# A change to a kernel

A Trainium2 kernel in raw Bass. Each change is traced through the code before it is run; then its result is given, and at the end why.

## The inputs

From the reference program:

~~~python
kernel_name = 'mk_prb_d1_jaxref_r8_855086'
_drawn_inputs = setup_inputs
def setup_inputs(seed: int=0):
    np.random.seed(seed)
    _w = jnp.asarray
    def _L0_attn_setup():
        import jax, jax.numpy as jnp
        import numpy as np
        DIM = 128
        NUM_HEADS = 16
        key = jax.random.key(seed)
        k_x, k_qw, k_qb, k_pw, k_pb = jax.random.split(key, 5)
        x = jax.random.normal(k_x, (2, 256, DIM), dtype=jnp.float32)
        s = 1.0 / np.sqrt(DIM)
        qkv_w = jax.random.uniform(k_qw, (3 * DIM, DIM), minval=-s, maxval=s, dtype=jnp.float32)
        qkv_b = jax.random.uniform(k_qb, (3 * DIM,), minval=-s, maxval=s, dtype=jnp.float32)
        proj_w = jax.random.uniform(k_pw, (DIM, DIM), minval=-s, maxval=s, dtype=jnp.float32)
        proj_b = jax.random.uniform(k_pb, (DIM,), minval=-s, maxval=s, dtype=jnp.float32)
        return {'x': x, 'qkv_w': qkv_w, 'qkv_b': qkv_b, 'proj_w': proj_w, 'proj_b': proj_b}
    _L0_attn_in = _L0_attn_setup()
    def _L0_ffn_setup():
        import jax, jax.numpy as jnp
        import numpy as np
        B, T, D, H, E, TOPK = (2, 256, 128, 512, 8, 2)
        def sq_relu(x):
            return jnp.square(jax.nn.relu(x))
        key = jax.random.key(seed)
        ks = jax.random.split(key, 6)
        s = 0.02
        return {'x': jax.random.normal(ks[0], (B, T, D), dtype=jnp.float32), 'W_router': jax.random.normal(ks[1], (D, E), dtype=jnp.float32) * s, 'W_up': jax.random.normal(ks[2], (E, D, H), dtype=jnp.float32) * s, 'W_down': jax.random.normal(ks[3], (E, H, D), dtype=jnp.float32) * s, 'W_sh_up': jax.random.normal(ks[4], (D, H), dtype=jnp.float32) * s, 'W_sh_down': jax.random.normal(ks[5], (H, D), dtype=jnp.float32) * s}
    _L0_ffn_in = _L0_ffn_setup()
    _d = {'L0_attn_x': _L0_attn_in['x'], 'L0_attn_qkv_w': _L0_attn_in['qkv_w'], 'L0_attn_qkv_b': _L0_attn_in['qkv_b'], 'L0_attn_proj_w': _L0_attn_in['proj_w'], 'L0_attn_proj_b': _L0_attn_in['proj_b'], 'L0_ffn_W_router': _L0_ffn_in['W_router'], 'L0_ffn_W_up': _L0_ffn_in['W_up'], 'L0_ffn_W_down': _L0_ffn_in['W_down'], 'L0_ffn_W_sh_up': _L0_ffn_in['W_sh_up'], 'L0_ffn_W_sh_down': _L0_ffn_in['W_sh_down']}
    _x0 = _d['L0_attn_x']
    _d['L0_attn_x'] = jax.random.normal(jax.random.fold_in(jax.random.key(seed), 1), (16, 256, 128), dtype=_x0.dtype)
    del _x0
    return _d
def setup_inputs(seed=0):
    import zlib
    import numpy as np
    out = dict(_drawn_inputs(seed))
    spreads = {}
    factors = {'L0_ffn_W_router': 3.229, 'L0_ffn_W_up': 3.105, 'L0_ffn_W_down': 2.84}
    for name, (base, spread) in spreads.items():
        noise = np.random.default_rng([zlib.crc32(name.encode()), seed]).standard_normal(out[name].shape)
        drawn = base * np.exp(spread * noise) if base else spread * noise
        out[name] = jnp.asarray(drawn.astype(out[name].dtype))
    for name, factor in factors.items():
        out[name] = (out[name] * factor).astype(out[name].dtype)
    return out
~~~

## The kernel

This version passes the check below. Parts that the changes do not touch are left out, as marked.

~~~python
from contextlib import ExitStack
import concourse.bass as bass
from concourse import mybir
F32 = mybir.dt.float32
F32R = mybir.dt.float32r
I32 = mybir.dt.int32
ALU = mybir.AluOpType
ACT = mybir.ActivationFunctionType
AX_X = mybir.AxisListType.X
P = 128
B, T, D = 16, 256, 128
NH, HD = 16, 8
QUADS, LANES = 4, 4
TT = T // P
TILES = B * TT
E, H = 8, 512
# ... lines 17 to 21 left out
VW = 32
ONE = 2 * HD
CHUNK = 4
CHUNKS = TILES // CHUNK
# ... lines 26 to 29 left out
PAIRS = TILES + E - 1
NT = 2 * PAIRS
LATE = FFNS - 4
# ... lines 33 to 38 stand in the diff
SHARE = (2, 1, 1, 1, 1, 1, 1, 1)
# ... lines 40 to 46 stand in the diff
            return ctx.enter_context(nc.sbuf_tensor(name, shape, dt))
        def bank(name, n=1):
            return ctx.enter_context(nc.psum_tensor(name, [P, 512 * n], F32))
        def sem(name):
            return ctx.enter_context(nc.semaphore(name))
        X = sb("X", [P, TILES, D])
        xT_hi = sb("xT_hi", [P, B * T], F32R)
        xT_lo = sb("xT_lo", [P, B * T], F32R)
        up_hi = sb("up_hi", [P, H], F32R)
        up_lo = sb("up_lo", [P, H], F32R)
        block_w = sb("block_w", [P, 4, H])
        block_hi = sb("block_hi", [P, 2, H], F32R)
        block_lo = sb("block_lo", [P, 2, H], F32R)
        block_relu = sb("block_relu", [P, 2, 2 * T])
        down_w = sb("down_w", [P, FFNS, HC, D])
        w_hi = sb("w_hi", [P, E + 3 * D], F32R)
        w_lo = sb("w_lo", [P, E + 3 * D], F32R)
        wv_hi, wv_lo = (w[:, E:E + D] for w in (w_hi, w_lo))
# ... lines 65 to 67 left out
        ident = sb("ident", [P, P])
        bias = sb("bias", [P, 2])
        bias_rows = sb("bias_rows", [P, 2 * D])
# ... lines 71 to 81 left out
        place_of = sb("place_of", [P, 2, TILES], I32)
        pair_hi = sb("pair_hi", [P, 2, P], F32R)
        pair_lo = sb("pair_lo", [P, 2, P], F32R)
# ... lines 85 to 92 stand in the diff
        k_bands = sb("k_bands", [P, BANDS, QUADS, T], F32R)
        v_ones = sb("v_ones", [P, 2, TT, NH * VW])
        probs = sb("probs", [P, 4, 1024])
        maxes = sb("maxes", [P, 2, TT, LANES, 2])
        max_rows = sb("max_rows", [8, 2, T], F32R)
        out_raw = sb("out_raw", [P, 2, T])
        recips = sb("recips", [P, 2, 2 * TT * LANES])
        attn = sb("attn", [P, TT, D])
# ... lines 101 to 116 stand in the diff
            return down_w[:, LATE:].rearrange("p e c d -> p (e c d)")[:, k * w:k * w + w].rearrange("p (t e) -> p t e", e=E)
        sbank = bank("sbank", 2)
        tbank = bank("tbank", 2)
        obank = bank("obank")
        pbank = bank("pbank")
        wbank = bank("wbank")
        fbank = bank("fbank")
        s_half = [sbank[:, 512 * k:512 * k + 512] for k in range(2)]
        t_half = [tbank[:, 512 * k:512 * k + 512] for k in range(2)]
        tokens_loaded = [sem(f"tokens_loaded{c}") for c in range(5)]
# ... lines 127 to 136 left out
        v_ones_set = sem("v_ones_set")
# ... lines 138 to 141 left out
        bias_in_bank = sem("bias_in_bank")
        bias_ready = sem("bias_ready")
        variances_ready = sem("variances_ready")
        roots_ready = sem("roots_ready")
        rstd_ready = sem("rstd_ready")
# ... lines 147 to 149 left out
        pooled_ready = sem("pooled_ready")
        chunk_turned = sem("chunk_turned")
# ... lines 152 to 157 stand in the diff
        expert_starts_ready = sem("expert_starts_ready")
        selectors_ready = sem("selectors_ready")
        same_ready = sem("same_ready")
        later_ready = sem("later_ready")
        tile_sums_done = sem("tile_sums_done")
        tile_sums_kept = sem("tile_sums_kept")
        counts_kept = sem("counts_kept")
        chosen_ready = sem("chosen_ready")
# ... lines 166 to 183 left out
        resid_biased = sem("resid_biased")
        qk_projected = sem("qk_projected")
# ... lines 186 to 192 stand in the diff
        relu_ready = sem("relu_ready")
        hidden0_ready = sem("hidden0_ready")
# ... lines 195 to 204 left out
        values_done = sem("values_done")
# ... lines 206 to 214 left out
        def wait(eng, s, n):
            if n > 0:
                eng.wait_ge(s, n)
# ... lines 218 to 239 left out
        def _(sp):
            xv = x.rearrange("b (t p) d -> p (b t) d", p=P)
            ov = out.rearrange("b (t p) d -> p (b t) d", p=P)
            def tokens(k, t0, t1):
                sp.dma_start(X[:, t0:t1, :], xv[:, t0:t1, :]).then_inc(tokens_loaded[k], 16)
            tokens(0, 0, 4)
            for k, (dst, src) in enumerate(((wst[:], wqkvT), (rows[0:1, 0:384], bqkv), (rows[0:1, 384:512], bproj),
                                            (wrouter[:], w_router))):
                sp.dma_start(dst, src).then_inc(weights_loaded[k], 16)
# ... lines 249 to 255 left out
            for n in range(2):
                for q in range(LANES):
                    for g in range(2):
                        to = 64 * n + 16 * q + HD * g
# ... lines 260 to 283 left out
            def store(c):
                sp.wait_ge(batch_final, c + 1)
                sp.dma_start(ov[:, c * TT:c * TT + TT, :], X[:, c * TT:c * TT + TT, :]).then_inc(stored, 16)
            def body(b):
# ... lines 288 to 291 left out
                if has_maxima(b):
                    maxima(b + 1, 0)
                    wait(sp, batch_added, b)
# ... lines 295 to 304 left out
            def routed():
                sp.wait_ge(scattered[0], 16 * TILES)
                sp.wait_ge(scattered[1], 16 * TILES)
                def load(q, slot):
                    rows_ = slots[bass.ds(q * 2 * P, 2 * P), :].rearrange("(k p) d -> p k d", p=P)
                    sp.dma_start(xs[slot], rows_).then_inc(pair_loaded[slot], 16)
                def load_next(q, slot):
                    sp.wait_ge(pair_turned, q + 1)
                    load(q + 4, slot)
                    sp.wait_ge(block_lo_ready, q + 1)
                    load_w(q + 4, slot)
                def store_result(q, r):
                    sp.wait_ge(result_ready, q + 1)
                    rows_ = results[bass.ds(q * 2 * P, 2 * P), :].rearrange("(k p) d -> p k d", p=P)
                    sp.dma_start(rows_, ys[:, 2 * r:2 * r + 2, :]).then_inc(result_stored[r], 16)
                for q in range(4):
                    if q == 2:
                        sp.wait_ge(batch_projected, ROUTED_AT)
# ... lines 323 to 335 left out
            for b in ITERATIONS:
                body(b)
                if b in (1, 2, 4, 5):
                    if b == 4:
                        sp.wait_ge(places_ready, 2)
# ... lines 341 to 346 stand in the diff
                    routed()
            for c in range(len(FINAL), B):
                store(c)
            sp.wait_ge(stored, 16 * B)
        @block.gpsimd
        def _(pool):
            nc.gpsimd.memset(ident[:], 0.0).then_inc(ident_ready, 1)
            pool.wait_ge(ident_ready, 1)
            nc.gpsimd.affine_select(out=ident[:], in_=ident[:], compare_op=ALU.not_equal, fill=1.0, base=0,
                                    pattern=[[-1, P]], channel_multiplier=1).then_inc(ident_ready, 1)
            nc.gpsimd.memset(k_bands[:].bitcast(F32), 1.0).then_inc(bands_set, 1)
            nc.gpsimd.memset(v_ones[:], 0.0).then_inc(v_ones_set, 1)
# ... lines 359 to 367 stand in the diff
                nc.gpsimd.iota(block_index[:], pattern=[[1, PAIRS]], base=0, channel_multiplier=0,
                               allow_small_or_imprecise_dtypes=True).then_inc(selectors_ready, 1)
            def add_bias(b):
                pool.wait_ge(resid_loaded[b % 2], 16 * (b // 2 + 1))
                x2 = resid[:, b % 2, :].rearrange("p (t d) -> p t d", t=TT)
                nc.gpsimd.tensor_tensor(x2, x2, bias_rows[:, D:].unsqueeze(1).to_broadcast([P, TT, D]),
                                        ALU.add).then_inc(resid_biased, 1)
# ... lines 375 to 398 left out
            for h in range(2):
# ... lines 400 to 410 stand in the diff
                                                  ALU.subtract, ALU.mult)
# ... lines 412 to 417 left out
            def place():
# ... lines 419 to 421 left out
                for k in range(2):
                    link(nc.gpsimd.tensor_tensor(work, spot, table(1 + k), ALU.mult))
                    link(nc.gpsimd.tensor_tensor(halves[:, :, 0:4], work[:, :, 0:4], work[:, :, 4:8], ALU.add))
                    link(nc.gpsimd.tensor_tensor(halves[:, :, 4:6], halves[:, :, 0:2], halves[:, :, 2:4], ALU.add))
# ... lines 426 to 432 stand in the diff
                    add_bias(b)
# ... lines 434 to 436 left out
                if b == ROUTED_AT + 1:
# ... lines 438 to 443 stand in the diff
                        if FIRST <= (b, j) < (ROUTED_AT + 1, 0) and sent < 2 * TILES:
# ... lines 445 to 456 left out
        def _(act):
            def high_part(c):
                act.wait_ge(chunk_turned, c + 1)
                nc.scalar.activation(xT_hi[:, 512 * c:512 * c + 512], t_half[c % 2], ACT.Copy).then_inc(xT_hi_ready, 1)
            def roots(k, t0, t1):
                act.wait_ge(variances_ready, k)
                nc.scalar.activation(norms[:, 1, t0:t1], norms[:, 0, t0:t1], ACT.Sqrt).then_inc(roots_ready, 1)
            def standardise(c):
                for t in range(CHUNK * c, CHUNK * c + CHUNK):
                    ins = nc.scalar.activation(X[:, t, :], X[:, t, :], ACT.Identity, bias=norms[:, 2, t:t + 1],
                                               scale=norms[:, 1, t:t + 1])
                ins.then_inc(scaled_ready, 1)
            def prepare(c):
                if c == 1:
                    roots(2, CHUNK, 3 * CHUNK)
                    act.wait_ge(rstd_ready, 2)
# ... lines 473 to 482 stand in the diff
            act.wait_ge(bias_ready, 1)
            def after(b):
                if b == -2:
# ... lines 486 to 489 left out
                    act.dma_start(dst[:, 0:4 * some].rearrange("p (n w) -> p n w", w=some),
                                  src.unsqueeze(1).to_broadcast([P, 4, some])).then_inc(slots_zeroed, 16)
# ... lines 492 to 506 stand in the diff
                for qk in range(2):
                    ins = nc.scalar.activation(part_hi[:, c % 2, qk, :], pbank[:, qk * T:qk * T + T], ACT.Identity,
                                               bias=bias[:, qk:qk + 1])
                ins.then_inc(qk_hi_ready, 1)
            def keep_output(c, n):
                act.wait_ge(values_done, c * QUADS + 2 * n + 2)
                wait(act, out_turned, 2 * (c - 1) + n + 1)
                nc.scalar.activation(out_raw[:, n], obank[:, n * T:n * T + T], ACT.Copy).then_inc(out_kept, 1)
            def keep_maxima(c, n):
                act.wait_ge(maxes_turned, 2 * c + n + 1)
                wait(act, maxes_placed[n], 16 * c)
                a = T * (1 - n)
                nc.scalar.activation(max_rows[:, n, :], wbank[0:8, a:a + T], ACT.Copy).then_inc(max_rows_ready, 1)
            def keep_attn_T(c, with_maxima):
# ... lines 521 to 523 left out
                wait(act, batch_projected, c)
                nc.scalar.activation(attn_T[:], wbank[:, 0:T], ACT.Copy).then_inc(attn_T_ready, 1)
            def relu(c, n):
                act.wait_ge(up_done, 2 * c + n + 1)
                if n == 0:
                    wait(act, hidden1_ready, c)
                else:
                    act.wait_ge(hidden0_ready, c + 1)
                nc.scalar.activation(relu_T[:], fbank[:], ACT.Relu).then_inc(relu_ready, 1)
# ... lines 533 to 536 left out
            def square(c):
                act.wait_ge(relu_ready, 2 * c + 1)
                wait(act, batch_projected, c)
                nc.scalar.activation(hidden_T[:, 0:2, :].rearrange("p c m -> p (c m)"), relu_T[:], ACT.Square).then_inc(hidden0_ready, 1)
            def body(b):
                F, A, N, Q = has_end(b), has_values(b), has_maxima(b), has_projections(b)
                for j in range(SLOTS):
                    if A:
                        act.wait_ge(scores_T_done, b * SLOTS + j + 1)
                        wait(act, values_done, b * QUADS + j // 2 - 1)
                        nc.scalar.activation(probs[:, j % 4, :], tbank[:], ACT.Exp, scale=SCALE).then_inc(exps_ready, 1)
# ... lines 548 to 562 left out
                    if j == 4 and F:
                        keep_attn_T(b - 1, N)
                    if j == 4 and N:
# ... lines 566 to 571 stand in the diff
                    act.wait_ge(s, n)
            def step(p, i, c):
                if has(p + 1):
                    act.wait_ge(block_w_loaded[(c + 1) % 4], i * 16 + ((c + 1) // 4 + 1) * 16)
                    wait_any(block_up_done, p * 2)
                    nc.scalar.activation(block_hi[:, (c + 1) % 2, :], block_w[:, (c + 1) % 4, :], ACT.Copy).then_inc(block_hi_ready, 1)
                if has(p):
                    for k in range(2):
                        act.wait_ge(block_up_done, p * 2 + (k + 1))
                        wait_any(block_squared, p * 2 + (k - 1))
                        nc.scalar.activation(block_relu[:, k, :], (t_half, (wbank[:], fbank[:]))[c % 2][k], ACT.Relu).then_inc(block_relu_ready, 1)
                if has(p + 1):
                    act.wait_ge(pair_turned, p + 2)
                    nc.scalar.activation(pair_hi[:].rearrange("p k d -> p (k d)"), s_half[0][:, 0:2 * P],
                                         ACT.Copy).then_inc(pair_hi_ready, 1)
                if has(p - 1):
# ... lines 588 to 590 left out
                    nc.scalar.activation(ys[:, 2 * r:2 * r + 2, :].rearrange("p k d -> p (k d)"), pbank[:, 0:2 * D],
                                         ACT.Copy).then_inc(result_ready, 1)
            for b in ITERATIONS:
# ... lines 594 to 599 stand in the diff
            chain = [0]
            def link(ins):
# ... lines 602 to 604 left out
            def statistics(t0, t1):
                for t in range(t0, t1):
                    nc.vector.bn_stats(stats[:, t, :], X[:, t, :]).then_inc(dve_link, 1)
                chain[0] += t1 - t0
                dve.wait_ge(dve_link, chain[0])
                for t in range(t0, t1):
                    nc.vector.bn_aggr(mean_var[:, t, :], stats[:, t, :]).then_inc(dve_link, 1)
                chain[0] += t1 - t0
                dve.wait_ge(dve_link, chain[0])
                nc.vector.tensor_scalar(norms[:, 0, t0:t1], mean_var[:, t0:t1, 1], EPS, None, ALU.add).then_inc(variances_ready, 1)
            def inverse_roots(k, t0, t1):
                dve.wait_ge(roots_ready, k)
                v, y, z, w = (norms[:, n, t0:t1] for n in range(4))
                link(nc.vector.reciprocal(z, y))
                link(nc.vector.tensor_tensor(w, z, z, ALU.mult))
                link(nc.vector.tensor_tensor(w, w, v, ALU.mult))
                link(nc.vector.tensor_scalar(w, w, -0.5, 1.5, ALU.mult, ALU.add))
                link(nc.vector.tensor_tensor(y, w, z, ALU.mult))
                nc.vector.scalar_tensor_tensor(out=z, in0=mean_var[:, t0:t1, 0], scalar=-1.0, in1=y, op0=ALU.mult,
                                               op1=ALU.mult).then_inc(rstd_ready, 1)
                dve.wait_ge(rstd_ready, k)
# ... lines 626 to 630 left out
            def low_part(c):
                dve.wait_ge(xT_hi_ready, c + 1)
                cols = slice(512 * c, 512 * c + 512)
                nc.vector.tensor_tensor(xT_lo[:, cols], t_half[c % 2], xT_hi[:, cols].bitcast(F32),
                                        ALU.subtract).then_inc(xT_lo_ready, 1)
# ... lines 636 to 648 stand in the diff
            statistics(0, CHUNK)
            for k in range(1, 3):
# ... lines 651 to 668 left out
            nc.vector.tensor_copy(bias_rows[:], wbank[:, 128:384]).then_inc(bias_ready, 1)
# ... lines 670 to 673 left out
            nc.vector.tensor_tensor(w_lo[:, 0:E], wrouter[:], w_hi[:, 0:E].bitcast(F32), ALU.subtract).then_inc(wrouter_split, 1)
            dve.wait_ge(ident_ready, 2)
            nc.vector.tensor_reduce(same[:], ident[:].rearrange("p (k e) -> p e k", e=E), AX_X, ALU.add).then_inc(same_ready, 1)
            dve.wait_ge(tokens_loaded[1], 16)
# ... lines 678 to 682 left out
            def choose(j):
# ... lines 684 to 689 left out
                def first(k):
                    link(nc.vector.tensor_reduce(chosen_rows[:, 2, :], work, AX_X, ALU.max))
                    link(nc.vector.tensor_tensor(table(1 + k), work, bc(chosen_rows[:, 2, :]), ALU.is_equal))
# ... lines 693 to 699 stand in the diff
                if j == 2:
                    best(0, p)
                if j == 3:
                    first(0)
                if j == 4:
                    link(nc.vector.scalar_tensor_tensor(out=rest, in0=table(1), scalar=-2.0, in1=p, op0=ALU.mult, op1=ALU.add))
                if j == 5:
# ... lines 707 to 713 stand in the diff
                    link(nc.vector.tensor_scalar(chosen_rows[:, 2, :], chosen_rows[:, 2, :], 1e-6, None, ALU.add))
                    link(nc.vector.reciprocal(chosen_rows[:, 3, :], chosen_rows[:, 2, :]))
                    for k in range(2):
                        link(nc.vector.tensor_tensor(chosen_rows[:, k, :], chosen_rows[:, k, :], chosen_rows[:, 3, :], ALU.mult))
            def place(j):
# ... lines 719 to 726 left out
                if j == 1:
# ... lines 728 to 731 left out
                    nc.vector.tensor_scalar(tile_counts[:, 4, 1:E], ends[:, 0:E - 1], float(2 * P), None, ALU.mult).then_inc(expert_starts_ready, 1)
# ... lines 733 to 739 left out
                if j == 4:
                    nc.vector.tensor_scalar(block_down[:], block_expert[:], 1.0, float(H), ALU.add, ALU.mult).then_inc(block_expert_ready, 1)
                    nc.vector.tensor_scalar(block_up[:], block_expert[:], float(P), None, ALU.mult).then_inc(block_expert_ready, 1)
            def low_qk(c):
# ... lines 744 to 748 left out
                ins.then_inc(qk_lo_ready, 1)
            def row_maxima(c, j):
                g, pair = j // 2, j % 2
                dve.wait_ge(scores_done, c * SLOTS + j + 1)
                wait(dve, maxes_turned, 2 * (c - 1) + g // 2 + 1)
# ... lines 754 to 756 left out
            def hidden1(c):
                dve.wait_ge(relu_ready, 2 * c + 2)
                wait(dve, batch_projected, c)
                nc.vector.tensor_tensor(hidden_T[:, 2:4, :].rearrange("p c m -> p (c m)"), relu_T[:], relu_T[:],
                                        ALU.mult).then_inc(hidden1_ready, 1)
            def last_squares(n):
# ... lines 763 to 775 stand in the diff
                m = wbank[:, 0:TT * P].rearrange("p (t q c) -> p t q c", t=TT, q=LANES)
                nc.vector.reciprocal(recips[:, n, :].rearrange("p (t q g) -> p t q g", t=TT, q=LANES), m[:, :, :, ONE::HD]).then_inc(recips_ready, 1)
# ... lines 778 to 785 left out
            def add_batch(c):
# ... lines 787 to 790 left out
                if c < B - 1:
                    nc.vector.tensor_tensor(early[:, c, :] if c < EARLY else Xf[:, c * TT * D:(c + 1) * TT * D], fbank[:, 0:T],
                                            resid[:, c % 2, :], ALU.add).then_inc(batch_added, 1)
                else:
                    nc.vector.tensor_tensor(X[:, c * TT:c * TT + TT, :], sbank[:].rearrange("p (t w) -> p t w", t=TT)[:, :, 0:D],
                                            resid[:, c % 2, :].rearrange("p (t d) -> p t d", t=TT), ALU.add).then_inc(batch_added, 1)
            def first_expert(c):
                dve.wait_ge(batch_added, c + 1)
                dve.wait_ge(rows_gathered[c % 2], (c // 2 + 1) * 64)
                for t in range(TT):
                    o = X[:, c * TT + t, :]
                    nc.vector.scalar_tensor_tensor(out=o, in0=gathered[:, c % 2, t, :], scalar=chosen_rows[:, 0, c * TT + t:c * TT + t + 1],
                                                   in1=early[:, c, t * D:t * D + D] if c < EARLY else o, op0=ALU.mult, op1=ALU.add).then_inc(first_expert_added, 1)
            def second_expert(c):
                dve.wait_ge(first_expert_added, (c + 1) * TT)
                for t in range(TT):
                    o = X[:, c * TT + t, :]
                    ins = nc.vector.scalar_tensor_tensor(out=o, in0=gathered[:, c % 2, TT + t, :], scalar=chosen_rows[:, 1, c * TT + t:c * TT + t + 1],
                                                         in1=o, op0=ALU.mult, op1=ALU.add)
                ins.then_inc(batch_final, 1)
            def body(b):
                F, A, N, Q = has_end(b), has_values(b), has_maxima(b), has_projections(b)
# ... lines 813 to 818 stand in the diff
                        place(PLACE[b, j])
                    if N:
# ... lines 821 to 829 left out
                    if j in (1, 2) and b == B - 1:
# ... lines 831 to 838 stand in the diff
                        add_batch(b - 1)
# ... lines 840 to 842 left out
            def step(p, i, c):
# ... lines 844 to 847 left out
                if has(p):
                    for k in range(2):
# ... lines 850 to 852 left out
                        nc.vector.tensor_tensor(hr[:, c % 2, 2 * k:2 * k + 2, :].rearrange("p c m -> p (c m)"), block_relu[:, k, :],
                                                block_relu[:, k, :], ALU.mult).then_inc(block_squared, 1)
# ... lines 855 to 869 left out
        def _(pe):
            def three(o, lh, ll, rh, rl):
                nc.tensor.matmul(o, lh, rl, start=True, stop=False)
                nc.tensor.matmul(o, ll, rh, start=False, stop=False)
                return nc.tensor.matmul(o, lh, rh, start=False, stop=True)
            def transposed(c):
# ... lines 876 to 879 left out
                else:
                    pe.wait_ge(pooled_ready, c + 1 - (CHUNKS - POOLED))
                wait(pe, xT_lo_ready, c - 1)
                for t in range(CHUNK):
                    ins = nc.tensor.transpose(t_half[c % 2][:, t * P:t * P + P], X[:, CHUNK * c + t, :], ident[:])
                ins.then_inc(chunk_turned, 1)
# ... lines 886 to 898 stand in the diff
            for qk in range(2):
                a = 1024 + D * qk
                nc.tensor.matmul(wbank[:, qk:qk + 1], rows[0:1, a:a + D], rows[0:1, 512:513], start=True, stop=True)
            nc.tensor.matmul(wbank[:, 128:384], rows[0:1, 512:640], rows[0:1, 256:512],
                             start=True, stop=True).then_inc(bias_in_bank, 1)
            fill(6)
# ... lines 905 to 946 stand in the diff
                    if c == 0:
                        pe.wait_ge(counts_kept, 1)
# ... lines 949 to 964 left out
            def last_up(n):
                pe.wait_ge(maxes_ready, B * SLOTS)
# ... lines 967 to 975 left out
            def last_project():
                pe.wait_ge(attn_T_ready, B)
# ... lines 978 to 991 left out
            def turn_attn(c):
                pe.wait_ge(attn_ready, 2 * c + 2)
                for t in range(TT):
                    ins = nc.tensor.transpose(wbank[:, t * P:t * P + P], attn[:, t, :], ident[:])
                ins.then_inc(attn_turned, 1)
            def values(c, g):
# ... lines 998 to 1003 stand in the diff
                for kt in range(TT):
                    for q in range(LANES):
                        e = probs[:, (2 * g + 1 - q // 2) % 4, (2 * (q % 2) + kt) * T:(2 * (q % 2) + kt + 1) * T]
# ... lines 1007 to 1009 left out
                ins.then_inc(values_done, 1)
            def scores(b, j):
                N, A = has_maxima(b), has_values(b)
                g, pair = j // 2, j % 2
                r, r1 = b % BANDS, (b + 1) % BANDS
                if N:
                    if j == 0:
                        pe.wait_ge(bands_placed[(b + 1) % 2], 96 * ((b + 1) // 2 + 1))
                    wait(pe, maxes_ready, (b + 1) * SLOTS + j)
                if A:
# ... lines 1020 to 1023 left out
                    wait(pe, exps_ready, b * SLOTS + j)
# ... lines 1025 to 1040 left out
            def body(b):
                F, A, N, Q = has_end(b), has_values(b), has_maxima(b), has_projections(b)
                for j in range(SLOTS):
                    if b == -1 and j == 0:
                        pe.wait_ge(v_ones_set, 2)
                        pe.wait_ge(weights_loaded[4], 16 * NH)
# ... lines 1047 to 1050 left out
                    if j == 0:
                        if A:
                            wait(pe, attn_ready, 2 * b - 1)
# ... lines 1054 to 1080 left out
                    if j == 3:
                        if F and A:
# ... lines 1083 to 1090 stand in the diff
                        if N:
                            if b == 0:
# ... lines 1093 to 1102 left out
                    if j == 6 and A:
                        if F:
                            pe.wait_ge(attn_T_ready, b)
                        if N:
                            pe.wait_ge(max_rows_ready, 2 * b + 3)
                        turn(b, 0)
# ... lines 1109 to 1115 stand in the diff
                        route(ROUTE[b, j])
            def wait_any(s, n):
# ... lines 1118 to 1148 left out
                    pe.reg_load(experts[(c - 1) % 2], block_down[0:1, bass.ds(p + 1, 1)])
            def routed():
# ... lines 1151 to 1157 stand in the diff
                pe.wait_ge(block_expert_ready, 2)
                pe.wait_ge(down_loaded, 16 * E)
                steps(step, pe)
                pe.wait_ge(result_ready, PAIRS)
            for b in ITERATIONS:
                body(b)
                if b == -1:
                    pe.wait_ge(xT_lo_ready, CHUNKS)
# ... lines 1166 to 1186 left out
~~~

## The check

Each version is built for the chip and then run in the instruction-level simulator with its race detector on. The run must end, and the outputs must be finite and agree with the reference within bounds. A version can fail by a data race, a semaphore race, a deadlock, NaN or inf, wrong values, a read of memory that it has not written, or a refusal by the build. The simulator fills memory that was never written with NaN and refuses most reads of bytes that still belong to an earlier tile.

## Change 1, to the kernel above

~~~diff
--- before.py
+++ after.py
@@ -33,6 +33,7 @@
 ROUTED_AT = 8
 TURN = {(-2, 3): 1, (-2, 5): 2, (-1, 0): 3, (-1, 2): 4, (-1, 4): 5, (-1, 6): 6, (-1, 7): 7}
 ROUTE = {(-2, 2): 0, (-1, 1): 1, (-1, 3): 2, (-1, 4): 3, (-1, 5): 4, (-1, 7): 5, (0, 0): 6, (0, 1): 7}
+STATISTICS = (-2, 7)
 CHOOSE = {(0, 3): (0, 1), (0, 4): (2,), (0, 5): (3,), (0, 6): (4,), (0, 7): (5,), (1, 0): (6,), (3, 0): (7,)}
 PLACE = {(1, 2): 0, (1, 3): 1, (2, 2): 2, (3, 2): 3, (4, 2): 4}
 FIRST = (1, 6)
@@ -40,7 +41,7 @@
 EARLY = 1
 FINAL = {(ROUTED_AT + 1 + (c + 1) // 2, 0 if c % 2 else 5): c for c in range(B - 1)}
 WIDE = 256
-FILL = {(-2, 3): 22, (-1, 0): 16}
+FILL = {(-2, 3): 22, (-1, 0): 16, (0, 3): 3, (0, 4): 3, (0, 5): 3, (0, 6): 2, (0, 7): 4}
 def build(nc, x, wqkvT, bqkv, wprojT, bproj, w_router, w_up, w_down, w_sup, w_sdown, slots, results, out):
     with ExitStack() as ctx:
         def sb(name, shape, dt=F32):
@@ -85,8 +86,12 @@
         gathered = sb("gathered", [P, 2, 2 * TT, D])
         resid = sb("resid", [P, 2, TT * D])
         early = sb("early", [P, EARLY, TT * D])
-        later = sb("later", [P, 2, TILES * E])
+        later = sb("later", [P, 2, TILES * E], F32R)
         same = sb("same", [P, E])
+        same_once = sb("same_once", [P, E], F32R)
+        sel = sb("sel", [P, 2, P], F32R)
+        chosen = sb("chosen", [P, TILES, E], F32R)
+        tile_sums = sb("tile_sums", [P, 2, P], F32R)
         part_hi = sb("part_hi", [P, 2, 2, T], F32R)
         part_lo = sb("part_lo", [P, 2, 2, T], F32R)
         q_bands = sb("q_bands", [P, BANDS, QUADS, T], F32R)
@@ -101,16 +106,24 @@
         attn_T = sb("attn_T", [P, T])
         relu_T = sb("relu_T", [P, 2 * T])
         hidden_T = sb("hidden_T", [P, HC, T])
+        v_late = sb("v_late", [P, B - 10, TT * (E + D)])
         rows = probs[0:1].rearrange("p a b -> p (a b)")
-        sel = gathered[:, 0, 0:2, :]
         rawsh = out_raw[:].rearrange("p n t -> p (n t)")
         wst = gathered[:, 1].rearrange("p a d -> p (a d)")[:, 0:3 * D]
         xs = [a.rearrange("p (k d) -> p k d", d=D)[:, 2 * k:2 * k + 2]
               for a in (gathered[:, 1].rearrange("p a d -> p (a d)"), relu_T[:]) for k in range(2)]
         hr = probs[:, 0:2].rearrange("p r (c m) -> p r c m", c=HC)
         ys = gathered[:, 0]
+        def v_home(c):
+            w = TT * (E + D)
+            if c < 7:
+                a = block_w[:].rearrange("p r h -> p (r h)")[:, c * w:c * w + w]
+            elif c < 10:
+                a = block_relu[:].rearrange("p r h -> p (r h)")[:, (c - 7) * w:(c - 6) * w]
+            else:
+                a = v_late[:, c - 10, :]
+            return a.rearrange("p (t w) -> p t w", t=TT)
         last_hidden = block_w[:].rearrange("p r (c m) -> p (r c) m", m=T)[:, 0:HC]
-        tile_sums = gathered[:, 0, 2:4, :]
         counts = down_w[:, LATE:].rearrange("p e c d -> p (e c d)")[:, 6 * TILES * E:7 * TILES * E + E]
         def table(k):
             w = TILES * E
@@ -152,6 +165,7 @@
         xT_hi_ready = sem("xT_hi_ready")
         xT_lo_ready = sem("xT_lo_ready")
         logits_ready = sem("logits_ready")
+        v_kept = sem("v_kept")
         exp_logits_ready = sem("exp_logits_ready")
         dve_link = sem("dve_link")
         pool_link = sem("pool_link")
@@ -186,7 +200,6 @@
         qk_hi_ready = sem("qk_hi_ready")
         qk_lo_ready = sem("qk_lo_ready")
         bands_placed = [sem("bands_placed0"), sem("bands_placed1")]
-        v_projected = sem("v_projected")
         v_ready = sem("v_ready")
         attn_turned = sem("attn_turned")
         attn_T_ready = sem("attn_T_ready")
@@ -341,6 +354,7 @@
                     for e in {1: range(2), 2: range(2, 4), 4: range(4, 6), 5: range(6, 8)}[b]:
                         sp.dma_start(down_w[:, e + 1], w_down[e].rearrange("(c p) d -> p c d", p=P)).then_inc(down_loaded, 16)
                 if b == 6:
+                    sp.wait_ge(v_ready, 7)
                     for q in range(4):
                         load_w(q, q)
                 if b == ROUTED_AT:
@@ -359,9 +373,9 @@
             pool.wait_ge(v_ones_set, 1)
             nc.gpsimd.memset(v_ones[:].rearrange("p r t (h c) -> p (r t h) c", c=VW)[:, :, ONE:ONE + 1], 1.0).then_inc(v_ones_set, 1)
             def selectors():
-                nc.gpsimd.memset(sel, 1.0).then_inc(selectors_ready, 1)
+                nc.gpsimd.memset(sel[:].bitcast(F32), 1.0).then_inc(selectors_ready, 1)
                 pool.wait_ge(selectors_ready, 1)
-                nc.gpsimd.affine_select(out=sel[:, 0, :], in_=sel[:, 0, :], compare_op=ALU.is_gt, fill=0.0, base=0,
+                nc.gpsimd.affine_select(out=sel[:, 0, :], in_=sel[:, 0, :].bitcast(F32), compare_op=ALU.is_gt, fill=0.0, base=0,
                                         pattern=[[1, P]], channel_multiplier=-1).then_inc(selectors_ready, 1)
                 nc.gpsimd.iota(tile_starts[:], pattern=[[2 * P, TILES]], base=0, channel_multiplier=0,
                                allow_small_or_imprecise_dtypes=True).then_inc(selectors_ready, 1)
@@ -400,11 +414,12 @@
                 nc.gpsimd.tensor_copy(later[:, h, 0:TILES * E].rearrange("p (t e) -> p t e", e=E),
                                       same[:].unsqueeze(1).to_broadcast([P, TILES, E])).then_inc(later_ready, 1)
                 pool.wait_ge(later_ready, 2 * h + 1)
-                nc.gpsimd.affine_select(out=later[:, h, 0:TILES * E], in_=later[:, h, 0:TILES * E], compare_op=ALU.is_gt, fill=0.0,
+                nc.gpsimd.affine_select(out=later[:, h, 0:TILES * E], in_=later[:, h, 0:TILES * E].bitcast(F32), compare_op=ALU.is_gt, fill=0.0,
                                         base=-P * h, pattern=[[1, TILES * E]], channel_multiplier=-1).then_inc(later_ready, 1)
+            nc.gpsimd.tensor_copy(same_once[:], same[:]).then_inc(later_ready, 1)
             pool.wait_ge(shared_up_loaded, 16)
             split(rawsh)
-            pool.wait_ge(rstd_ready, 3)
+            pool.wait_ge(rstd_ready, 4)
             for c in range(CHUNKS - POOLED, CHUNKS):
                 for t in range(CHUNK * c, CHUNK * c + CHUNK):
                     ins = nc.gpsimd.tensor_scalar(X[:, t, :], X[:, t, :], mean_var[:, t, 0:1], norms[:, 1, t:t + 1],
@@ -426,7 +441,17 @@
                     link(nc.gpsimd.tensor_tensor(spots, halves[:, :, 4:5], halves[:, :, 5:6], ALU.add))
                     nc.gpsimd.tensor_copy(place_of[:, k, :], chosen_rows[:, 2, :]).then_inc(places_ready, 1)
                     pool.wait_ge(places_ready, k + 1)
+            def keep_values(c):
+                pool.wait_ge(v_kept, c + 1)
+                wait(pool, values_done, (c - 1) * QUADS)
+                nc.gpsimd.tensor_tensor(
+                    v_ones[:, c % 2, :, :].rearrange("p t (h c) -> p t h c", c=VW)[:, :, :, 0:HD],
+                    v_home(c)[:, :, E:].rearrange("p t (h d) -> p t h d", d=HD),
+                    bias_rows[:, 0:D].rearrange("p (h d) -> p h d", d=HD).unsqueeze(1).to_broadcast([P, TT, NH, HD]),
+                    ALU.add).then_inc(v_ready, 1)
             pool.wait_ge(bias_ready, 1)
+            pool.wait_ge(v_ones_set, 2)
+            keep_values(0)
             sent, fetched = 0, 0
             for b in range(B):
                 if b < 2:
@@ -438,6 +463,8 @@
                     for r in range(2):
                         pool.wait_ge(result_stored[r], 16 * ((PAIRS + 1 - r) // 2))
                 for j in range(SLOTS):
+                    if j == 2 and b + 1 < B:
+                        keep_values(b + 1)
                     if b > 1 and j == 3:
                         add_bias(b)
                     for k in range(SHARE[j]):
@@ -473,10 +500,11 @@
                     standardise(1)
                     standardise(2)
                 if c == 3:
-                    roots(3, 3 * CHUNK, TILES)
+                    roots(3, 3 * CHUNK, 5 * CHUNK)
                     act.wait_ge(rstd_ready, 3)
                     standardise(3)
                     standardise(4)
+                    roots(4, 5 * CHUNK, TILES)
                 high_part(c)
             roots(1, 0, CHUNK)
             high_part(0)
@@ -492,15 +520,22 @@
                     act.dma_start(dst[:, 4 * some:], src[:, 0:all_ - 4 * some]).then_inc(slots_zeroed, 16)
             def routing(b, j):
                 if (b, j) == (0, 2):
-                    act.wait_ge(logits_ready, CHUNKS)
-                    nc.scalar.activation(table(0).rearrange("p t e -> p (t e)"), fbank[:, 0:TILES * E], ACT.Exp,
-                                         scale=-1.0).then_inc(exp_logits_ready, 1)
+                    act.wait_ge(v_kept, B)
+                    for c0, c1, a in ((0, 7, block_w), (7, 10, block_relu), (10, B, v_late)):
+                        n = (c1 - c0) * TT
+                        a = a[:].rearrange("p r h -> p (r h)")[:, 0:n * (E + D)].rearrange("p (t w) -> p t w", t=n)
+                        nc.scalar.activation(table(0)[:, c0 * TT:c1 * TT, :], a[:, :, 0:E], ACT.Exp, scale=-1.0).then_inc(exp_logits_ready, 1)
                 if (b, j) == (1, 0):
                     act.wait_ge(tile_sums_done, 1)
-                    nc.scalar.activation(tile_sums.rearrange("p h d -> p (h d)"), fbank[:, 0:2 * P], ACT.Copy).then_inc(tile_sums_kept, 1)
+                    nc.scalar.activation(tile_sums[:].rearrange("p h d -> p (h d)"), fbank[:, 0:2 * P], ACT.Copy).then_inc(tile_sums_kept, 1)
                 if (b, j) == (1, 1):
                     act.wait_ge(counted, 1)
                     nc.scalar.activation(counts, fbank[:, 0:TILES * E + E], ACT.Copy).then_inc(counts_kept, 1)
+            def keep_route(c):
+                for h, b in enumerate((fbank, obank)):
+                    act.wait_ge(logits_ready, 2 * c + h + 1)
+                    nc.scalar.activation(v_home(2 * c + h), b[:].rearrange("p (t w) -> p t w", t=TT)[:, :, 0:E + D],
+                                         ACT.Copy).then_inc(v_kept, 1)
             def high_qk(c):
                 act.wait_ge(qk_projected, c + 1)
                 wait(act, bands_placed[c % 2], 96 * (c // 2))
@@ -566,6 +601,8 @@
                         keep_maxima(b + 1, 0)
                     if (b, j) in TURN:
                         prepare(TURN[b, j])
+                    if (b, j) in ROUTE:
+                        keep_route(ROUTE[b, j])
                     routing(b, j)
             def wait_any(s, n):
                 if not isinstance(n, int) or n > 0:
@@ -594,6 +631,7 @@
                 body(b)
                 after(b)
                 if b == ROUTED_AT:
+                    act.wait_ge(v_ready, 10)
                     steps(step, act)
         @block.vector
         def _(dve):
@@ -636,13 +674,14 @@
             def prepare(c):
                 if c == 1:
                     inverse_roots(2, CHUNK, 3 * CHUNK)
-                    for k in range(2, 5):
-                        dve.wait_ge(tokens_loaded[k], 16)
-                    statistics(3 * CHUNK, TILES)
+                    dve.wait_ge(tokens_loaded[2], 16)
+                    statistics(3 * CHUNK, 5 * CHUNK)
                 else:
                     low_part(c - 1)
                 if c == 2:
-                    inverse_roots(3, 3 * CHUNK, TILES)
+                    inverse_roots(3, 3 * CHUNK, 5 * CHUNK)
+                if c == 4:
+                    inverse_roots(4, 5 * CHUNK, TILES)
             nc.vector.memset(rows[0:1, 512:1024], 1.0)
             nc.vector.memset(q_bands[:].bitcast(F32), 0.0).then_inc(bands_set, 1)
             dve.wait_ge(tokens_loaded[0], 16)
@@ -693,7 +732,7 @@
                 if j == 0:
                     for e in range(E):
                         nc.vector.memset(rank[:, e:e + 1], float(E - e))
-                    dve.wait_ge(exp_logits_ready, 1)
+                    dve.wait_ge(exp_logits_ready, 3)
                     link(nc.vector.tensor_scalar(p, p, 1.0, None, ALU.add))
                 if j == 1:
                     link(nc.vector.reciprocal(p, p))
@@ -707,7 +746,7 @@
                     best(1, rest)
                 if j == 6:
                     first(1)
-                    nc.vector.tensor_tensor(table(5), table(1), table(2), ALU.add).then_inc(chosen_ready, 1)
+                    nc.vector.tensor_tensor(chosen[:], table(1), table(2), ALU.add).then_inc(chosen_ready, 1)
                 if j == 7:
                     dve.wait_ge(places_ready, 2)
                     link(nc.vector.tensor_tensor(chosen_rows[:, 2, :], chosen_rows[:, 0, :], chosen_rows[:, 1, :], ALU.add))
@@ -763,13 +802,6 @@
                 o = last_hidden[:, 2 * n:2 * n + 2, :].rearrange("p c m -> p (c m)")
                 dve.wait_ge(last_relu_ready, n + 1)
                 nc.vector.tensor_tensor(o, o, o, ALU.mult).then_inc(last_squared, 1)
-            def keep_values(c):
-                dve.wait_ge(v_projected, c + 1)
-                nc.vector.tensor_tensor(
-                    v_ones[:, c % 2, :, :].rearrange("p t (h c) -> p t h c", c=VW)[:, :, :, 0:HD],
-                    pbank[:, 0:2 * D].rearrange("p (t h d) -> p t h d", t=TT, d=HD),
-                    bias_rows[:, 0:D].rearrange("p (h d) -> p h d", d=HD).unsqueeze(1).to_broadcast([P, TT, NH, HD]),
-                    ALU.add).then_inc(v_ready, 1)
             def normalise(c, n):
                 dve.wait_ge(out_turned, 2 * c + n + 1)
                 wait(dve, attn_turned, c)
@@ -813,6 +845,10 @@
                 for j in range(SLOTS):
                     if (b, j) in TURN:
                         prepare(TURN[b, j])
+                    if (b, j) == STATISTICS:
+                        for k in range(3, 5):
+                            dve.wait_ge(tokens_loaded[k], 16)
+                        statistics(5 * CHUNK, TILES)
                     for k in CHOOSE.get((b, j), ()):
                         choose(k)
                     if (b, j) in PLACE:
@@ -831,8 +867,6 @@
                         last_squares(j - 1)
                     if j == 4 and F and A:
                         hidden1(b - 1)
-                    if j == 5 and N:
-                        keep_values(b + 1)
                     if j == 6 and A:
                         normalise(b, 0)
                     if j == 7 and F:
@@ -886,13 +920,16 @@
             def route(c):
                 pe.wait_ge(wrouter_split, 1)
                 pe.wait_ge(xT_lo_ready, c + 1)
-                for t in range(CHUNK * c, CHUNK * c + CHUNK):
-                    cols = slice(t * P, t * P + P)
-                    ins = three(fbank[:, t * E:t * E + WIDE], xT_hi[:, cols], xT_lo[:, cols], w_hi[:, 0:WIDE], w_lo[:, 0:WIDE])
-                ins.then_inc(logits_ready, 1)
-            def fill(n):
+                for h, b in enumerate((fbank, obank)):
+                    wait(pe, v_kept, 2 * c + h - 1)
+                    for t in range(TT):
+                        a = (2 * c + h) * T + t * P
+                        cols = slice(a, a + P)
+                        ins = three(b[:, t * WIDE:t * WIDE + WIDE], xT_hi[:, cols], xT_lo[:, cols], w_hi[:, 0:WIDE], w_lo[:, 0:WIDE])
+                    ins.then_inc(logits_ready, 1)
+            def fill(n, to=wbank[:, 384:512]):
                 for _ in range(n):
-                    nc.tensor.matmul(obank[:, 0:P], ident[:], ident[:], start=True, stop=True)
+                    nc.tensor.matmul(to, ident[:], ident[:], start=True, stop=True)
             pe.wait_ge(ident_ready, 2)
             fill(11)
             pe.wait_ge(bias_spread, 1)
@@ -905,42 +942,32 @@
             transposed(0)
             fill(7)
             pe.wait_ge(wqk_split, 1)
-            chosen = table(5).rearrange("p t e -> p (t e)")
+            all_chosen = chosen[:].rearrange("p t e -> p (t e)")
             def sum_tiles():
                 pe.wait_ge(chosen_ready, 1)
                 pe.wait_ge(selectors_ready, 4)
                 for h in range(2):
-                    ins = nc.tensor.matmul(fbank[:, h * P:h * P + P], chosen[:, h * P:h * P + P], sel[:, 1, :], start=True, stop=True)
+                    ins = nc.tensor.matmul(fbank[:, h * P:h * P + P], all_chosen[:, h * P:h * P + P], sel[:, 1, :], start=True, stop=True)
                 ins.then_inc(tile_sums_done, 1)
             def count():
                 pe.wait_ge(tile_sums_kept, 1)
-                pe.wait_ge(later_ready, 4)
+                pe.wait_ge(later_ready, 5)
                 n = TILES * E
-                nc.tensor.matmul(fbank[:, 0:n], sel[:, 0, :], chosen, start=True, stop=False)
+                nc.tensor.matmul(fbank[:, 0:n], sel[:, 0, :], all_chosen, start=True, stop=False)
                 for h in range(2):
                     nc.tensor.matmul(fbank[:, 0:n], tile_sums[:, h, :], later[:, h, 0:n], start=False, stop=h == 1)
                 for h in range(2):
-                    ins = nc.tensor.matmul(fbank[:, n:n + E], tile_sums[:, h, :], same[:], start=h == 0, stop=h == 1)
+                    ins = nc.tensor.matmul(fbank[:, n:n + E], tile_sums[:, h, :], same_once[:], start=h == 0, stop=h == 1)
                 ins.then_inc(counted, 1)
             def tokens_T(c):
                 cols = slice(c * T, c * T + T)
                 return xT_hi[:, cols], xT_lo[:, cols]
             def project(c):
                 pe.wait_ge(xT_lo_ready, c // 2 + 1)
-                wait(pe, v_ready, c - 1)
+                wait(pe, qk_lo_ready, c)
                 for qk in range(2):
                     ins = three(pbank[:, qk * T:qk * T + T], wqk_hi[:, qk, :], wqk_lo[:, qk, :], *tokens_T(c))
                 ins.then_inc(qk_projected, 1)
-            def project_values(c):
-                if c + 1 < B:
-                    pe.wait_ge(qk_lo_ready, c + 2)
-                else:
-                    pe.wait_ge(v_ready, c)
-                h, l = tokens_T(c)
-                for t in range(TT):
-                    s = slice(t * P, t * P + P)
-                    ins = three(pbank[:, t * D:t * D + D], h[:, s], l[:, s], wv_hi, wv_lo)
-                ins.then_inc(v_projected, 1)
             def up(c, n):
                 if n == 0:
                     wait(pe, batch_added, c)
@@ -998,6 +1025,8 @@
                 pe.wait_ge(exps_ready, c * SLOTS + 2 * g + 2)
                 if g == 0:
                     pe.wait_ge(v_ready, c + 1)
+                    if c == 0:
+                        pe.wait_ge(v_kept, B)
                     wait(pe, out_kept, 2 * c)
                 if g == 2:
                     pe.wait_ge(out_kept, 2 * c + 1)
@@ -1083,8 +1112,6 @@
                             up(b - 1, 1)
                         if b == B - 1:
                             last_down(0)
-                        if N:
-                            project_values(b + 1)
                     if j == 4:
                         if F:
                             turn_attn(b - 1)
@@ -1109,7 +1136,7 @@
                         values(b, 2)
                     if j == 7 and F and A:
                         down_and_project(b - 1, 1)
-                    fill(FILL.get((b, j), 0))
+                    fill(FILL.get((b, j), 0), wbank[:, 384:512] if b < 0 else fbank[:, 0:P])
                     if (b, j) in TURN:
                         transposed(TURN[b, j])
                     if (b, j) in ROUTE:
@@ -1151,7 +1178,6 @@
                 pe.wait_ge(maxes_ready, (ROUTED_AT + 2) * SLOTS)
                 pe.wait_ge(exps_ready, (ROUTED_AT + 1) * SLOTS)
                 pe.wait_ge(qk_lo_ready, ROUTED_AT + 3)
-                pe.wait_ge(v_ready, ROUTED_AT + 2)
                 pe.wait_ge(attn_ready, 2 * ROUTED_AT + 1)
                 pe.wait_ge(max_rows_ready, 2 * ROUTED_AT + 3)
                 pe.wait_ge(batch_added, ROUTED_AT)
~~~

### Trace

1. Hunks in order.
 - Constants: `STATISTICS` is added and `FILL` gains five slots at b=0.
 - SBUF: `later` becomes F32R. `same_once`, `sel`, `chosen`, `tile_sums` and `v_late` get their own storage. `v_home` maps batches onto `block_w`, `block_relu` and `v_late`.
 - Semaphores: `v_kept` is new and `v_projected` is gone.
 - SP: waits `v_ready` 7 before the first `load_w`.
 - Pool: F32R selectors, `rstd_ready` 4, and `keep_values` moves here.
 - ACT: roots are split 3/4, `Exp` reads SBUF, `keep_route` empties fbank and obank, and `v_ready` 10 is awaited before `steps`.
 - DVE: statistics are split, `exp_logits_ready` is 3, `chosen` is written, `keep_values` is removed.
 - PE: `route` alternates fbank/obank. `fill` moves from obank to `wbank[:, 384:512]`, or to fbank for b ≥ 0. `project_values` is removed. `values` waits `v_kept`.

2. `v_home` sizes. w = 2·136 = 272. `block_w` holds 2048 floats and 7·272 = 1904. `block_relu` holds 1024 and 3·272 = 816. `v_late` holds six batches, 10 to 15. The three `Exp` reads use n = 14, 6 and 12 tiles, 32 in all. Shapes agree.

3. Is `route` ordered against its drain? At c=0 no wait applies (−1, 0). At c=1, h=0 PE waits `v_kept` 1, the drain of fbank by c=0; at h=1 it waits 2. At c=7 it waits 13 and 14. ACT awaits `logits_ready` 2c+h+1 and PE increments once per bank. Each tile's `three` finishes before the next group opens in that bank. The counts close.

4. Can routing and turning lock up? `route(3)` at (-1,4) needs `xT_lo_ready` 4, from `prepare(4)` at (-1,2). `route(5)` at (-1,7) needs 6, from `prepare(6)` at (-1,6). ACT drains at the end of the same slot in which PE routes. No cycle is visible.

5. Statistics split. `variances_ready` reaches 3 in DVE `prepare(1)` at (-2,3) and 4 at (-2,7). ACT `roots(4, ...)` sits in `prepare(3)` at (-1,0). DVE's `inverse_roots(4, ...)` is at (-1,2), after its `low_part(3)`, which awaits ACT's `high_part(3)`; ACT issues that after `roots(4)` without awaiting rstd 4. Pool then gets `rstd_ready` 4, ahead of `transposed(5)` at (-1,4). That order closes. The token ranges behind `tokens_loaded[2]` to `[4]` are left out, so their match stays open.

6. Pool `keep_values`. It reads only SBUF, so the Trainium skill's PSUM rule against GpSimd is not touched. `keep_values(0)` awaits `v_kept` 1 and `v_ones_set` 2. At b=0 c=1 has no values wait, since the other half of `v_ones` is fresh. At b=7 c=8 waits `values_done` 28, which covers batches 0 to 6, and batch 6 is the last user of half 0. At b=14 c=15 waits 56, through batch 13. The write-after-read closes.

7. Reuse of the homes. SP's `load_w(q, q)` at b=6 waits `v_ready` 7, which covers batches 0 to 6 in `block_w`. ACT writes `block_relu` after `v_ready` 10, given by `keep_values(9)` at Pool b=8, j=2, before Pool's `result_stored` wait at b=9. No deadlock.

8. Counting operands. `sel`, `later`, `same_once`, `tile_sums` and `chosen` hold small integers, at most 128, written before `selectors_ready` 4, `later_ready` 5, `tile_sums_kept` 1 and `chosen_ready` 1. `later_ready` increments are 2+2+1 = 5. Values and counts close.

9. pbank without v. `project(c)` waits `qk_lo_ready` c. ACT's high part precedes DVE's low part there, so the bank is empty. The removed `v_ready` waits guarded DVE's read of v in pbank, which is also removed.

10. fbank fills at (0,3) to (0,7). Could they meet ACT's last drain? PE's `scores` first waits `exps_ready` b·8+j, which at j=3 is 3. The third `Exp` of scores is behind `keep_route(7)` of (0,1) on ACT's strict FIFO queue, so the drain is finished.

11. wbank fills in the prelude. PE issues `nc.tensor.matmul(wbank[:, 128:384], ...).then_inc(bias_in_bank, 1)`, then at once `fill(6)`, then `transposed(0)` and `fill(7)`. The new default is `to=wbank[:, 384:512]`. DVE executes `nc.vector.tensor_copy(bias_rows[:], wbank[:, 128:384]).then_inc(bias_ready, 1)` on the product of that matmul. Does PE wait `bias_ready` before the fill? No wait stands between the `bias_in_bank` matmul and `fill(6)`. The wait lines of DVE are left out, but a DVE wait could order this read after the fills only through a later PE increment, and `bias_in_bank` is given before them.

12. Do the disjoint columns rescue it? wbank is one 512-float, 2 KiB bank. Columns 384 to 511 and 128 to 383 share it on all four quadrants. The Trainium skill's page "PSUM — Partial Sum Buffer" states that a TensorE write and a VectorE read in one bank and quadrant collide even at disjoint columns, and calls for guarding by bank. The kernel's own discipline agrees: `values` at g=2 waits `out_kept` 2c+1 although it writes the other half of obank. The old `fill` went to obank, which nobody read then.

13. The later wbank fills, at (-2,3) and (-1,0), come after the bias reads and before maxima reach wbank, so they add nothing.

14. Weighing. The numeric and semaphore rearrangement closes in the printed lines; the token ranges and the SBUF total (growth 9632 bytes) cannot be formed. The prelude pair, PE writing `wbank[:, 384:512]` while DVE reads `wbank[:, 128:384]`, is unordered on every schedule and is the first fault met. The forecast is a PSUM bank conflict; the residual doubt is whether the left-out DVE waits put the read behind the fills or the detector ignores disjoint columns.

Verdict before the run: it fails with a data race (chance of passing: 33 in 100).

### Result

The version failed with a data race.

~~~text
PsumBankConflict: PSUM bank conflict (core 0): DVE READ(wbank) and the earlier PE WRITE(wbank) both use PSUM bank 6, partitions 0-31, and nothing orders them: the earlier instruction is PE instruction #31 and engine DVE is only synchronized with PE instructions through #24.
Prior Instruction I-3733 :  PE Matmult out=[dt.float32@wbank_set+384:[[512, 128], [1, 128]]] in=[dt.float32@ident_set:[[128, 128], [1, 128]], dt.float32@ident_set:[[128, 128], [1, 128]]] start_tensor_calc=True stop_tensor_calc=True tile_size=(128, 128) tile_position=(0, 0) 
Current Instruction I-2503 : DVE TensorCopy wait:S[bias_in_bank]>=1 out=[dt.float32@bias_set:[[2, 128], [1, 2]]] in=[dt.float32@wbank_set:[[512, 128], [1, 2]]] 
~~~

## Trying a fix

Step 11 found it: PE #31, a write at `wbank_set+384`, is from the prelude fills, while DVE knows PE only through #24. The message's reader is the `bias` copy of columns 0 to 1. The default target must return to `obank`, unread until `logits_ready` 2.

~~~diff
--- before.py
+++ after.py
@@ -928,5 +928,5 @@
                         ins = three(b[:, t * WIDE:t * WIDE + WIDE], xT_hi[:, cols], xT_lo[:, cols], w_hi[:, 0:WIDE], w_lo[:, 0:WIDE])
                     ins.then_inc(logits_ready, 1)
-            def fill(n, to=wbank[:, 384:512]):
+            def fill(n, to=obank[:, 0:P]):
                 for _ in range(n):
                     nc.tensor.matmul(to, ident[:], ident[:], start=True, stop=True)
~~~

Only the three prelude fills use the default, so they leave wbank. ACT's first obank read waits for `logits_ready` 2, behind them in PE order. The slot fills still name wbank or fbank; those at (-2,3) follow `route(0)`, whose `wrouter_split` wait comes after both DVE bias copies. No count or space changes. The doubt left is a fault hidden by this one, in the statistics split, the value homes or the SBUF reuse. Chance of passing: 80 in 100.

The patched version passed the check.

The run, not made on a chip, confirms the cure: the three printed prelude fills use obank. Of the change only the move of these three fills to wbank is taken back. The try's "must return" is too strong: `pe.wait_ge(bias_ready, 1)` before `fill(7)` would order the `bias_rows` copy before those writes, and the `bias` copy too if it stands ahead of it in the left-out lines. The same wait before `fill(6)` would deadlock. The message has DVE synchronized through PE #24, the last transpose of `transposed(0)`, when it makes the `bias` copy, so DVE first waits for work that PE issues after `fill(6)`. The forecast's "after both DVE bias copies" is printed only for `bias_rows`; the other copy's place is a guess at left-out lines.

## Why change 1 failed

The deciding rule is that two engines need an order per PSUM bank and quadrant, disjoint columns included; the Trainium skill's PSUM page states it. Before the change `fill` wrote `obank[:, 0:P]`, another bank, and that protected the bias reads.

A chip can be harmed too: if the accesses overlap in time, the page reports `PSUM_COLLISION` and wrong data for the reader.

The trace in hindsight. Step 11, with the bank rule of step 12, decided it. Step 11 named the DVE read of `wbank[:, 128:384]` into `bias_rows`; the message reports the read of columns 0 to 1 into `bias`, whose line is left out. The bank and the two engines are the same, but the fills are not the ones that step 11 stressed. The printed PE instructions count 11 + 2 + 1 + 6 + 4 = 24 through `transposed(0)`, and `fill(7)` ends at #31. The reported write is therefore the last of `fill(7)`. DVE was already synchronized past `fill(6)`, through a wait in left-out lines, so the lack of a PE wait before `fill(6)` was not the reported fault. Step 13, "come after the bias reads", quotes no wait. The printed wait of `route(0)` for `wrouter_split`, an increment that DVE gives after the `bias_rows` copy, supports it, and the patched version passed with those slot fills still in wbank. The results settle both doubts of step 14: DVE's waits put the read behind `fill(6)` but not behind `fill(7)`, and the detector counts disjoint columns. The token ranges and SBUF total of step 14 are settled for the simulator by the patched version.

To carry over. When dummy matmuls are moved to another PSUM bank, list every other engine's read or write of that bank and quadrant that may be pending at each call, and look for waits that order the pair in one direction or the other, even where the columns are disjoint.
